# A change to a kernel

A Trainium2 kernel in raw Bass. Each change is traced through the code before it is run; then its result is given, and at the end why.

## The inputs

The reference program's inputs, by name, type and shape:

~~~text
x: float32 [6250, 256]
src: int32 [100000]
dst: int32 [100000]
L0_gnn_W: float32 [512, 256]
L0_gnn_b: float32 [256]
L0_mix_t: float32 [4]
L0_mix_w_qkv: float32 [256, 384]
L0_mix_mem_kv: float32 [2, 4, 32, 4]
L0_mix_w_out: float32 [128, 256]
L0_mix_b_out: float32 [256]
L0_mix_g_out: float32 [256]
L0_mix_g_pre: float32 [256]
L0_ffn_Wr: float32 [256, 8]
L0_ffn_br: float32 [8]
L0_ffn_ln_g: float32 [8, 256]
L0_ffn_ln_b: float32 [8, 256]
L0_ffn_W1: float32 [8, 256, 1024]
L0_ffn_b1: float32 [8, 1024]
L0_ffn_W2: float32 [8, 1024, 256]
L0_ffn_b2: float32 [8, 256]
~~~

## The kernel

This version passes the check below. Parts that the changes do not touch are left out, as marked.

~~~python
from contextlib import ExitStack
import concourse.bass as bass
from concourse import mybir
F32 = mybir.dt.float32
BF16 = mybir.dt.bfloat16
F32R = mybir.dt.float32r
I32 = mybir.dt.int32
U32 = mybir.dt.uint32
ALU = mybir.AluOpType
ACT = mybir.ActivationFunctionType
AX = mybir.AxisListType.X
ds = bass.ds
P = 128
N = 6250
D = 256
DC = D // P
NT = (N + P - 1) // P
# ... lines 18 to 20 left out
EFULL, EREST = EDGES // P, EDGES % P
# ... lines 22 to 24 left out
STEP_BLOCK = 8
PAIRS = STEP_BLOCK // 2
S_GROUP = 4
TILE_BITS = 6
BLOCKS = (EFULL + 1 + (NT - 1) + NT + STEP_BLOCK - 1) // STEP_BLOCK
RT = 6
ACCW = D + 2
# ... lines 32 to 47 left out
class Links:
    def __init__(self, eng, sem):
        self.eng, self.sem, self.count = eng, sem, 0
    def after(self, ins):
        self.count = self.count + 1
        ins.then_inc(self.sem, 1)
        self.eng.wait_ge(self.sem, self.count)
def until(eng, sem, value):
    if isinstance(value, int) and value <= 0:
        return
    eng.wait_ge(sem, value)
def stand_alone(eng, passed):
    eng.sem_inc(passed, 1)
def repeat(eng, links, body, first, end):
    start = links.count if links else 0
    body(first)
    if end - first <= 1:
        return
    per = (links.count - start) if links else 0
    with eng.Fori(first + 1, end) as i:
        if links:
            links.count = start + (i - first) * per if per else start
# ... lines 70 to 75 stand in the diff
    with ctx:
        def sb(name, shape, dt=F32):
            return ctx.enter_context(nc.sbuf_tensor(name, shape, dt))
        def shared(name, shape):
            with nc.sbuf_tensor(name + "_lent", shape, F32) as lent:
                pass
            return lent, sb(name, shape)
        def sem(name):
            return ctx.enter_context(nc.semaphore(name))
# ... lines 85 to 87 left out
        z_d = dram("z_d", (NT * P, D))
# ... lines 89 to 97 left out
        w1s = sb("w1s", [P, EXPERTS * DC * HIDDEN])
# ... lines 99 to 101 left out
        def lend(stage, n):
            at = taken[stage]
            taken[stage] += n
            if stage != "a":
                assert at + n <= EXPERTS * HC * D - LATE
                return w2s[:, LATE + at:LATE + at + n]
            if at + n <= LATE:
                return w2s[:, at:at + n]
            at = max(at, LATE)
            taken[stage] = at + n
            at += NT * KVW - LATE
            assert at + n <= EXPERTS * DC * HIDDEN
            return w1s[:, at:at + n]
        x_all = w1s[:, 0:NT * D].rearrange("p (t d) -> p t d", d=D)
# ... lines 116 to 126 stand in the diff
        mkT = lend("a", HID)[0:MEM]
        mv1 = lend("a", HID + 2)[0:MEM]
        thrL, thrF, Fr, cr, delta, pairs = (lend("a", NT) for _ in range(6))
        pairs = pairs.bitcast(I32)
        Lr = lend("a", NT + 1)
        firstlast = lend("a", 2 * EJ)
        ed_flat = lend("a", EJ * 2 * P)
        ed = ed_flat.bitcast(I32).rearrange("p (j k e) -> p j k e", j=EJ, k=2)
        steps_flat = lend("a", STEPS_J * 2 * P)
# ... lines 136 to 139 left out
        kmax, kmaxb, kmaxrow, ctxs, ctxT = (xn_flat[:, k * HID:(k + 1) * HID] for k in range(5))
        acc, acc_r = shared("acc", [P, NT + 1, ACCW])
        acc_flat = acc[:, :, :].rearrange("p t w -> p (t w)")
        edge_tabs, edge_tabs_r = shared("edge_tabs", [P, 2 * P * STEPS_J])
        srcT, dstT = edge_tabs[:, 0:P * STEPS_J].bitcast(I32), edge_tabs[:, P * STEPS_J:2 * P * STEPS_J]
# ... lines 145 to 150 stand in the diff
        ones_f, before_f, hot, seen, base, ranks, cum = (S_flat[:, k * P:k * P + n] for k, n in enumerate(
            (P, P, BUCKETS, BUCKETS, BUCKETS, BUCKETS, BUCKETS)))
        sort1 = S_flat[:, 7 * P:8 * P]
        edge, at_i = sort1[:, 0:2].bitcast(I32), sort1[:, 2:4].bitcast(I32)
        tile_i, tile_f, pos_f, row_i, row_f, bad_f = (sort1[:, 4 + k:5 + k] for k in range(6))
# ... lines 156 to 162 left out
        iota = sb("iota", [P, P])
        before = sb("before", [P, P], BF16)
# ... lines 165 to 172 left out
        Wr_s = sb("Wr_s", [P, DC, EXPERTS])
# ... lines 174 to 179 left out
        q_s = lend("b", HID)
        qT_s = lend("b", HID)
        o_s = lend("b", D)
        b_s = lend("b", D)
        u_s = lend("b", D)
        bacc = lend("b", HIDDEN)
        bres = lend("b", D)
        b2s = lend("b", D)
        w_qu = lend("b", DC * (HID + D)).rearrange("p (c n) -> p c n", c=DC)
        bg_bc, bo_bc, go_bc, M2, sB = (lend("b", D) for _ in range(5))
        drow_flat = lend("b", P * STEPS_J)[0:1, :]
        drow = drow_flat.rearrange("o (b k) -> o b k", k=STEP_BLOCK)
        packf = o_s[0:1, 0:P * STEPS_J // STEP_BLOCK]
        pack = drow_flat[:, 0:P * STEPS_J // STEP_BLOCK].bitcast(I32)
        cmpb = lend("b", 14 * 32).bitcast(BF16).rearrange("p (j d) -> p j d", j=14)
        sqj = lend("b", D)
        bsplit = lend("b", D // 2).bitcast(BF16)
        bu6 = [lend("c", RT * 2 * D).rearrange("p (t w) -> p t w", w=2 * D) for _ in range(2)]
        h6 = lend("c", RT * D).rearrange("p (t w) -> p t w", w=D)
# ... lines 199 to 202 left out
        def inacc(n, flat=acc_flat):
            moe_at[0] += n
            assert moe_at[0] <= (NT + 1) * ACCW
            return flat[:, moe_at[0] - n:moe_at[0]]
        xe = [inacc(PAYW) for _ in range(2)]
        xeT = [inacc(D) for _ in range(2)]
        w1c = [inacc(DC * HIDDEN) for _ in range(2)]
        b1c = [inacc(HC) for _ in range(2)]
        hT = [G_flat[:, k * HIDDEN:(k + 1) * HIDDEN] for k in range(2)]
        ys = [inacc(D) for _ in range(2)]
        acc_r_flat = acc_r[:, :, :].rearrange("p t w -> p (t w)")
        w2l = [inacc(HC * D, acc_r_flat) for _ in range(2)]
        hhi = [inacc(HIDDEN, acc_r_flat) for _ in range(2)]
        hlo = [S_r[:, :, :, :].rearrange("p a b n -> p (a b n)"), edge_tabs_r[:, 0:HIDDEN]]
        wnext = [inacc(2) for _ in range(2)]
        wnow = [inacc(2) for _ in range(2)]
        nid = [inacc(2)[:, 0:1].bitcast(I32) for _ in range(2)]
# ... lines 220 to 224 left out
        gpre = tiny(DC)
# ... lines 226 to 232 left out
        lng = tiny(EXPERTS * DC)
        lnb = tiny(EXPERTS * DC).rearrange("p (c e) -> p c e", c=DC)
        small2 = sb("small2", [P, 316])
# ... lines 236 to 243 left out
        idx = [tiny2(STEP_BLOCK).bitcast(I32) for _ in range(2)]
# ... lines 245 to 272 left out
        rn, nrm, ss6, ve, sd, rstd6, t2, sd2, r2, dl, e2, w1, w2 = (tiny3(RT) for _ in range(13))
# ... lines 274 to 284 left out
        bank = [ctx.enter_context(nc.psum_tensor(f"bank{i}", [P, 512], F32)) for i in range(8)]
        names = """consts_pool consts_dve weights_in neigh_in dve_links act_links sort_links edges_written edges_in
# ... lines 287 to 289 left out
            s_built p_ready acc_done idx_ready waits_passed
            xa_in kv_mm kv_act kv_dve kmaxT km_ready kmaxrowT kmaxrow_ready mk_exp ek_sub ek_exp ctx_mm
# ... lines 292 to 294 left out
            y_ready nrm_ready ve_ready sd_done h_ready t2_ready sd2_done hT_mm hT_ready
            lg_mm pick_ready e2_ready rank_mm pay_ready scattered
            mtab_cnt mtab_ready mtab_out moetab_in zrows""".split()
        s = {n: sem(n) for n in names}
        pair = {n: [sem(f"{n}{h}") for h in range(2)] for n in (
# ... lines 300 to 306 stand in the diff
        z_t = z_d.rearrange("(t p) d -> p t d", p=P)
        xnT_t = xnT_d.rearrange("t p d -> p t d")
        s_t = s_d.rearrange("t p d -> p t d")
        bu_t = bu_d.rearrange("t p d -> p t d")
        out_t = out.rearrange("(t p) d -> p t d", p=P)
        def units(body_iter, eng, links):
            repeat(eng, links, body_iter, 0, UN)
        def load_w2(eng, first, end, done):
            for e in range(first, end):
                eng.dma_start(w2s_r[:, e * HC * D:(e + 1) * HC * D].bitcast(F32R), w2hi_d[e]).then_inc(done, 16)
        def split(eng, links, hi, lo, v):
            links.after(eng.tensor_copy(hi.bitcast(F32R), v))
            return eng.tensor_tensor(lo.bitcast(F32R), v, hi, ALU.subtract)
# ... lines 320 to 323 left out
        def _(sp):
            def load_x(i):
                for h in range(2):
                    until(sp, pair["x_in"][h], 16 * i)
# ... lines 328 to 335 left out
            sp.dma_start(drow, step_d.rearrange("(o b k) -> o b k", o=1, k=STEP_BLOCK)).then_inc(s["drow_in"], 16)
            def store_unit(i, h, t0, nt):
                sp.wait_ge(pair["s_ready"][h], i + 1)
                sp.dma_start(s_t[:, ds(t0, nt), :], ss[h][:, 0:nt, :]).then_inc(pair["s_out"][h], 16)
                sp.wait_ge(pair["xnT_ready"][h], i + 1)
                sp.dma_start(xnT_t[:, ds(t0, nt), :], xnT[h][:, 0:nt, :]).then_inc(pair["xnT_out"][h], 16)
# ... lines 342 to 344 left out
            def stores(i, first=False):
                store_unit(i, 0, 6 * i, 3)
                if not first:
# ... lines 348 to 351 left out
            repeat(sp, None, stores, 1, UN)
# ... lines 353 to 355 left out
            for h in range(2):
                sp.wait_ge(pair["xnT_out"][h], 16 * (UN + 1 - h))
                sp.wait_ge(pair["s_out"][h], 16 * (UN + 1 - h))
            def load_a(t):
                until(sp, s["kv_mm"], t)
                sp.dma_start(xTs[:, :], xnT_d[ds(t, 1)].rearrange("o p d -> (o p) d")).then_inc(s["xa_in"], 16)
            repeat(sp, None, load_a, 0, NT - 1)
# ... lines 363 to 369 left out
            def io_b(t, first=False, last=False):
                if not last:
# ... lines 372 to 375 left out
                if not first:
# ... lines 377 to 381 left out
            def w1_of(e):
                return (w1s[:, ds(e * (DC * HIDDEN), DC * HIDDEN)].rearrange("p (c n) -> p c n", c=DC),
# ... lines 384 to 388 left out
            def io_split(t, q):
# ... lines 390 to 394 left out
                elif q > 0:
# ... lines 396 to 398 left out
            io_b(0, first=True)
            sp.wait_ge(s["M2_ready"], 1)
            repeat(sp, None, lambda t: io_load(t, *w1_of(t - 1)), 1, SPLIT_AT)
            for q in range(SPLITS):
                repeat(sp, None, lambda t: io_split(t, q), SPLIT_AT + q * EXPERTS, SPLIT_AT + (q + 1) * EXPERTS)
            io_b(SPLIT_END)
            store_split(EXPERTS - 1, SPLITS - 1, EXPERTS * SPLITS - 1)
            repeat(sp, None, io_b, SPLIT_END + 1, NT - 1)
            io_b(NT - 1, last=True)
# ... lines 408 to 411 left out
            def load_u(it, b, turn, nt):
                until(sp, pair["x1_out"][b], 16 * turn)
# ... lines 414 to 417 left out
            def route_io(turn, last=False):
                load_u(2 * turn + 1, 1, turn, RT)
                store_x1(2 * turn, 0, RT)
                load_u(2 * turn + 2, 0, turn + 1, 1 if last else RT)
                store_x1(2 * turn + 1, 1, RT)
            load_u(0, 0, 0, RT)
            sp.wait_ge(s["late_free"], 2)
            repeat(sp, None, route_io, 0, UN // 2 - 1)
# ... lines 426 to 435 left out
            def load_xe(i, h):
                r = sp.value_load(moetab[0:1, ds(2 * i + h, 1)], min_val=0, max_val=PADROW)
                until(sp, pair["xeT_ready"][h], i)
# ... lines 439 to 444 left out
            with sp.Fori(1, MOE_TILES // 2) as i:
# ... lines 446 to 449 left out
        def _(pool):
            def iota_f(ap, pattern, base, mult):
                return pool.iota(ap, pattern=pattern, base=base, channel_multiplier=mult, allow_small_or_imprecise_dtypes=True)
            iota_f(iota[:, :], [[1, P]], 0, 0)
# ... lines 454 to 462 left out
            def add_unit(i, h, t0, nt):
                pool.wait_ge(pair["xn_ready"][h], i + 1)
                until(pool, pair["s_out"][h], 16 * i)
                pool.tensor_tensor(ss[h][:, 0:nt, :], x_all[:, ds(t0, nt), :], xn[h][:, 0:nt, :], ALU.add).then_inc(pair["s_ready"][h], 1)
# ... lines 467 to 469 left out
            def sort_places():
                pool.wait_ge(s["unsorted_ready"], 2)
                with pool.If(pool.value_load(flag[0:1, 0:1], min_val=0, max_val=1) > 0):
                    def place(row):
                        pool.wait_ge(s["row_pos"], row + 1)
                        stand_alone(pool, s["waits_passed"])
                        for k in range(2):
                            pool.indirect_dma_start(out=edges_d.rearrange("r k (e o) -> (r k e) o", o=1),
                                                    out_offset=bass.IndirectOffsetOnAxis(ap=at_i[:, k:k + 1], axis=0),
                                                    in_=edge[:, k:k + 1], in_offset=None).then_inc(s["row_out"], 16)
                    repeat(pool, None, place, 0, EROWS)
                    pool.wait_ge(s["row_out"], 32 * EROWS)
            def step_rows():
                pool.wait_ge(s["ecol_ready"], 1)
                for j in range(STEPS_J):
                    pool.indirect_dma_start(out=steps_e[:, j].rearrange("p k e -> p (k e)"), out_offset=None,
# ... lines 486 to 491 left out
            with pool.Fori(1, UN) as i:
                adds(i)
            add_unit(UN, 0, NT - 1, 1)
            pool.wait_ge(s["tables_ready"], 2)
            for h in range(2):
# ... lines 497 to 520 stand in the diff
                stand_alone(pool, s["waits_passed"])
                for tt in range(nt):
                    for c in range(2):
                        pool.indirect_dma_start(out=bucket_d[:, :],
                                                out_offset=bass.IndirectOffsetOnAxis(ap=posi[0:rows, tt, c:c + 1], axis=0),
# ... lines 526 to 529 left out
            repeat(pool, None, scatters, 0, UN)
            scatters(UN, 1, TAIL, pay_last, posi_last)
            pool.wait_ge(s["mtab_ready"], 1)
            for e in range(EXPERTS):
                pool.indirect_dma_start(out=bucket_d[:, :], out_offset=bass.IndirectOffsetOnAxis(ap=padpos_i[:, e:e + 1], axis=0),
# ... lines 535 to 549 left out
            def add_y(i, h):
                pool.wait_ge(pair["ys_ready"][h], i + 1)
                until(pool, pair["y_add"][1 - h], 16 * (i + h))
                stand_alone(pool, s["waits_passed"])
                pool.indirect_dma_start(out=out[:, :], out_offset=bass.IndirectOffsetOnAxis(ap=nid[h], axis=0),
                                        in_=ys[h], in_offset=None, compute_op=ALU.add).then_inc(pair["y_add"][h], 16)
            def adds_y(i, last=False):
                for h in range(2):
                    if not last:
                        load_w2l(i + 1, h)
                    add_y(i, h)
            repeat(pool, None, adds_y, 0, MOE_TILES // 2 - 1)
            adds_y(MOE_TILES // 2 - 1, True)
        @block.scalar
        def _(act):
# ... lines 565 to 580 left out
            act.dma_start(w_neigh, gnn_W[D:2 * D, :].rearrange("(c p) n -> p c n", p=P)).then_inc(s["neigh_in"], 16)
# ... lines 582 to 585 left out
            def copy_xnT(i, h, nt):
                act.wait_ge(pair["xnT_mm"][h], i + 1)
                until(act, pair["xnT_out"][h], 16 * i)
                until(act, pair["z_mm"][h], i)
                if nt > 2:
                    act.activation(xnT[h][:, 2, :], bank[2 * h + 1][:, 0:D], ACT.Copy)
                n = min(nt, 2)
                act.activation(xnT[h][:, 0:n, :], bank[2 * h][:, 0:n * D].rearrange("p (t d) -> p t d", d=D),
# ... lines 594 to 602 left out
            for to, frm in ((w_qu[:, :, HID:HID + D], gnn_W[0:D, :].rearrange("(c p) n -> p c n", p=P)),
                            (w_qu[:, :, 0:HID], w_qkv[:, 0:HID].rearrange("(c p) n -> p c n", p=P)),
                            (w_kv, w_qkv[:, HID:3 * HID].rearrange("(c p) n -> p c n", p=P)),
                            (bg_bc[:, :], gnn_b.rearrange("(o d) -> o d", o=1).to_broadcast([P, D])),
                            (bo_bc[:, :], b_out.rearrange("(o d) -> o d", o=1).to_broadcast([P, D])),
                            (go_bc[:, :], g_out.rearrange("(o d) -> o d", o=1).to_broadcast([P, D])),
                            (br_bc, br.rearrange("(o d) -> o d", o=1).to_broadcast([P, EXPERTS])),
# ... lines 610 to 616 left out
            with nc.allow_non_contiguous_dma(reason="small parameters, transposed once"):
                for c in range(DC):
                    act.dma_start(gpre[:, c:c + 1], g_pre[c * P:(c + 1) * P].rearrange("(p o) -> p o", o=1)).then_inc(s["weights_in"], 16)
                    act.dma_start(lng.rearrange("p (e c) -> p e c", c=DC)[:, :, c:c + 1],
# ... lines 621 to 624 left out
            assert n_w + 3 * DC + 2 == N_WEIGHTS
            act.wait_ge(s["unsorted_ready"], 2)
            with act.If(act.value_load(flag[0:1, 0:1], min_val=0, max_val=1) > 0):
                act.dma_start(kept_d, edges_d).then_inc(s["edges_kept"], 16)
                act.wait_ge(s["edges_kept"], 16)
                def feed(row):
                    until(act, s["row_out"], 32 * row)
                    with nc.allow_non_contiguous_dma(reason="one edge per partition"):
                        act.dma_start(edge, kept_d[ds(row, 1)].rearrange("o k e -> e (o k)")).then_inc(s["row_in"], 16)
                repeat(act, None, feed, 0, EROWS)
                act.wait_ge(s["row_out"], 32 * EROWS)
                act.dma_start(ed[0:EP], edges_d.rearrange("(p j) k e -> p j k e", j=EJ)).then_inc(s["edges_in_again"], 16)
            repeat(act, None, copies, 1, UN - 1)
# ... lines 638 to 643 left out
            def kv(t):
                act.wait_ge(s["kv_mm"], t + 1)
                act.activation(kv_all[:, ds(t, 1), 0:2 * HID].rearrange("p o w -> p (o w)"), bank[4][:, 0:2 * HID], ACT.Copy,
                               scale=r16[:, ds(t, 1)]).then_inc(s["kv_act"], 1)
            act.wait_ge(s["rstd_ready"], 2)
            repeat(act, None, kv, 0, NT - 1)
            kv(NT - 1)
# ... lines 651 to 655 left out
            repeat(act, None, exp_k, 0, 6)
# ... lines 657 to 664 left out
            def copy_qT(t):
                act.wait_ge(s["qT_mm"], t + 1)
                until(act, s["o_mm"], t)
# ... lines 668 to 681 left out
            repeat(act, L, mix, 1, 24)
            repeat(act, L, mix_and_fold, 24, 40)
            repeat(act, L, mix, 40, NT)
            norm_o(NT - 1)
            def r_relu(it, b, nt=RT):
                for first in range(0, nt, 3):
                    act.wait_ge(s["y_ready"], 2 * it + first // 3 + 1)
                    y = bu6[b][:, first:min(first + 3, nt), D:2 * D]
# ... lines 690 to 700 left out
            def r_hT(it, nt):
                for half in range((nt + 2) // 3):
                    act.wait_ge(s["hT_mm"], 2 * it + half + 1)
                    left = min(nt - 3 * half, 3)
                    if left > 2:
                        act.activation(hT6[:, 3 * half + 2, :], bank[2 * half + 1][:, 0:D], ACT.Copy)
                    n = min(left, 2)
                    act.activation(hT6[:, 3 * half:3 * half + n, :], bank[2 * half][:, 0:n * D].rearrange("p (t d) -> p t d", d=D),
# ... lines 709 to 712 left out
            def route(turn, last=False):
                for b in range(2):
                    it = 2 * turn + b
                    r_sd(it, RT)
                    r_hT(it, RT)
                    r_relu(it + 1, 1 - b, 1 if last and b else RT)
                    r_e2(it, RT)
            r_relu(0, 0)
            repeat(act, L, route, 0, UN // 2 - 1)
# ... lines 722 to 725 left out
            def gelu(i, h):
                for c in range(HC):
                    if c % 4 == 0:
                        act.wait_ge(pair["h_mm"][h], 2 * i + c // 4 + 1)
                    if c == 0:
                        until(act, pair["y_mm"][h], i)
# ... lines 732 to 738 left out
            repeat(act, None, gelus, 0, MOE_TILES // 2)
        @block.vector
        def _(dve):
# ... lines 742 to 745 left out
            dve.memset(G[:, :, D:ACCW], 1.0)
# ... lines 747 to 757 left out
            dve.tensor_scalar(ident[:, :], iota[:, :], pcol, None, ALU.is_equal).then_inc(s["consts_dve"], 1)
            dve.tensor_scalar(before[:, :], iota[:, :], pcol, None, ALU.is_gt)
# ... lines 760 to 774 left out
            def norm_unit(i, h, t0, nt):
# ... lines 776 to 778 left out
                until(dve, pair["xnT_mm"][h], i)
                until(dve, pair["s_ready"][h], i)
# ... lines 781 to 785 left out
            def z_unit(i, h, nt):
                dve.wait_ge(pair["z_mm"][h], i + 1)
                until(dve, pair["z_out"][h], 16 * i)
# ... lines 789 to 793 left out
            def norm_iter(i, first=False, last=False):
                norm_unit(i, 0, 6 * i, 3)
                stats(i + 1, 0, 6 * i + 6, 1 if last else 3)
                if not first:
                    z_unit(i - 1, 0, 3)
                norm_unit(i, 1, 6 * i + 3, 3)
                if not last:
                    stats(i + 1, 1, 6 * i + 9, 3)
                if not first:
# ... lines 803 to 819 left out
            def sort_edges():
# ... lines 821 to 830 left out
                def count(b):
                    SL.after(dve.tensor_scalar(steps_flat[0:EP, 0:EJ * P], tiles, iota[0:EP, ds(b, 1)], None, ALU.is_equal))
                    SL.after(dve.tensor_reduce(hot[0:EP, ds(b, 1)], steps_flat[0:EP, 0:EJ * P], AX, ALU.add))
                repeat(dve, SL, count, 0, BUCKETS)
# ... lines 835 to 839 left out
                def sort_row(row):
# ... lines 841 to 843 left out
                    dve.tensor_scalar(hot, iota[:, 0:BUCKETS], tile_f, None, ALU.is_equal).then_inc(s["row_hot"], 1)
# ... lines 845 to 855 left out
                repeat(dve, SL, sort_row, 0, EROWS)
# ... lines 857 to 891 left out
            norm_iter(0, first=True)
# ... lines 893 to 895 left out
            for c in range(DC):
# ... lines 897 to 899 left out
            repeat(dve, L, norm_iter, 2, UN - 1)
            norm_iter(UN - 1, last=True)
# ... lines 902 to 910 left out
            for k, tab in ((0, srcT), (1, dstT)):
                to = tab[:, :].rearrange("e (p j) -> e j p", j=STEPS_J)
                for half, (j0, j1) in enumerate(((0, 4), (4, 7))):
                    dve.wait_ge(s["stepT_ready"], 2 * k + half + 1)
                    a = dve.tensor_copy(to[:, j0:j1, :], bank[2 * k + half][:, 0:(j1 - j0) * P].rearrange("e (j p) -> e j p", p=P))
# ... lines 916 to 922 left out
            L.after(dve.tensor_scalar(r16[:, :], r16[:, :], TINY, None, ALU.max))
            L.after(dve.reciprocal(r16[:, :], r16[:, :]))
            dve.tensor_scalar(r16[:, :], r16[:, :], float(D) ** 0.5, None, ALU.mult).then_inc(s["rstd_ready"], 1)
            dve.wait_ge(s["tables_ready"], 2)
# ... lines 927 to 932 stand in the diff
            def pair_tile(k):
                return drow[:, :, 2 * k:2 * k + 1].rearrange("o b k -> o (b k)")
            L.after(dve.scalar_tensor_tensor(out=packf, in0=pair_tile(PAIRS - 1), scalar=float(1 << TILE_BITS),
                                             in1=pair_tile(PAIRS - 2), op0=ALU.mult, op1=ALU.add))
            for k in range(PAIRS - 3, -1, -1):
# ... lines 938 to 954 stand in the diff
                        until(dve, s["acc_done"], pair_no)
                        tile = (word >> (TILE_BITS * (k // 2))) & ((1 << TILE_BITS) - 1)
                        tile = nc.s_assert_within(tile, 0, NT, skip_runtime_bounds_check_because="a count of at most NT tiles")
                        to = acc_flat[:, ds(tile * ACCW, ACCW)]
# ... lines 959 to 972 stand in the diff
            L.after(dve.tensor_reduce(km2, kmem, AX, ALU.max))
            L.after(dve.tensor_tensor(km1, km1, km2, ALU.max))
            dve.tensor_copy(kmaxb, km1.to_broadcast([P, HID])).then_inc(s["km_ready"], 1)
            dve.wait_ge(s["kmaxrowT"], 1)
            L.after(dve.tensor_copy(kmaxrow, bank[6][:, 0:P]))
            dve.tensor_tensor(mkT[:, :], mkT[:, :], kmaxrow[0:MEM], ALU.subtract).then_inc(s["kmaxrow_ready"], 1)
            def sub_k(g, nt=8, rows=P):
                until(dve, s["ctx_mm"], g + 0)
                dve.wait_ge(s["kv_act"], NT)
                dve.tensor_tensor(ek[0:rows, 0:nt, :], kv_all[0:rows, ds(8 * g, nt), 0:HID],
# ... lines 983 to 989 stand in the diff
            dve.scalar_tensor_tensor(out=ctxs, in0=bank[5][:, 0:HID], scalar=rS, in1=headmask,
                                     op0=ALU.mult, op1=ALU.mult).then_inc(s["ctx_ready"], 1)
            dve.wait_ge(s["ctxT_mm"], 1)
            dve.tensor_copy(ctxT, bank[6][:, 0:P]).then_inc(s["ctxT_ready"], 1)
# ... lines 994 to 996 left out
            def heads(v):
                return v.rearrange("p (h o) -> p h o", o=1).to_broadcast([P, HEADS, HD])
            def b_q1(t):
# ... lines 1000 to 1003 left out
                until(dve, s["u_out"], 16 * t)
# ... lines 1005 to 1010 left out
            def b_o1(t):
                dve.wait_ge(s["o_mm"], t + 1)
                dve.tensor_tensor(o_s, bank[7][:, 0:D], bo_bc[:, :], ALU.add).then_inc(s["o_evac"], 1)
            def b_o2(t):
                dve.wait_ge(s["o_nrm"], t + 1)
                dve.wait_ge(s["sb_in"], 16 * (t + 1))
                until(dve, s["bu_out"], 16 * t)
                L.after(dve.tensor_scalar(rnB, nrmB, TINY, None, ALU.max))
                L.after(dve.reciprocal(rnB, rnB))
                L.after(dve.scalar_tensor_tensor(out=o_s, in0=o_s, scalar=rnB, in1=go_bc[:, :], op0=ALU.mult, op1=ALU.mult))
                dve.tensor_tensor(b_s, o_s, sB[:, :], ALU.add).then_inc(s["bu_ready"], 1)
            B0 = A2 + 6
            def b_hooks(t, first=False):
                hk = {0: lambda: b_q1(t), 3: lambda: b_q2(t)}
                if not first:
                    hk[1] = lambda: b_o1(t - 1)
                    hk[6] = lambda: b_o2(t - 1)
                return hk
# ... lines 1029 to 1033 left out
            def with_split(hooks):
                def more(t):
                    n = t - SPLIT_AT - 1
                    def split_w2():
                        dve.wait_ge(s["w2raw_in"], 16 * (n + 1))
                        until(dve, s["w2_out"], 32 * n)
                        split(dve, L, w2hi, w2lo, w2raw).then_inc(s["w2_split"], 1)
                    return {**hooks(t), 5: split_w2}
                return more
            def fold_hooks(t):
                hk = b_hooks(t)
                e = t - 16
# ... lines 1046 to 1056 stand in the diff
            for k in range(3):
                to = brows[32 * k:32 * k + EXPERTS, :]
                L.after(dve.tensor_copy(brows[0:EXPERTS, :] if k == 0 else bsplit[0:EXPERTS, :], bres[0:EXPERTS, :]))
                part = brows[0:EXPERTS, :] if k == 0 else bsplit[0:EXPERTS, :]
                if k:
                    dve.tensor_copy(to, part)
                if k < 2:
# ... lines 1064 to 1070 stand in the diff
            L.after(dve.reciprocal(rdeg[:, :], rdeg[:, :]))
            for tt in range(RT):
                dve.memset(pay[:, tt, ID_AT:PAYW], 0.0)
            L.after(dve.memset(padrow, 0.0))
            dve.tensor_scalar(padrow[:, ID_AT:ID_AT + 1], pcol, float(NT * P), None, ALU.add).then_inc(s["late_free"], 1)
            def r_y(it, b, turn, nt=RT):
                dve.wait_ge(pair["bu_in"][b], 16 * (turn + 1))
# ... lines 1078 to 1111 left out
            def r_pick(it, nt, rows):
                dve.wait_ge(s["lg_mm"], it + 1)
                L.after(dve.tensor_tensor(lg[:, 0:nt, :], bank[6][:, 0:nt * EXPERTS].rearrange("p (t e) -> p t e", e=EXPERTS),
                                          br_bc.rearrange("p (o e) -> p o e", o=1).to_broadcast([P, nt, EXPERTS]), ALU.add))
# ... lines 1116 to 1124 left out
                i8 = iota8.rearrange("p (o e) -> p o e", o=1).to_broadcast([P, nt, EXPERTS])
                dve.tensor_tensor(oh1[:, 0:nt, :], i8, ixf[:, 0:nt, 0:1].to_broadcast([P, nt, EXPERTS]), ALU.is_equal)
                L.after(dve.tensor_tensor(oh2[:, 0:nt, :], i8, ixf[:, 0:nt, 1:2].to_broadcast([P, nt, EXPERTS]), ALU.is_equal))
# ... lines 1128 to 1131 left out
            def r_place(it, nt, pay=pay, posi=posi):
                dve.wait_ge(s["sd2_done"], it + 1)
                if nt == RT:
                    until(dve, s["scattered"], 16 * 2 * RT * it)
# ... lines 1136 to 1143 left out
                L.after(dve.tensor_tensor(rk[:, 0:nt, :], bank[5][:, 0:nt * EXPERTS].rearrange("p (t e) -> p t e", e=EXPERTS),
                                          eoff.rearrange("p (o e) -> p o e", o=1).to_broadcast([P, nt, EXPERTS]), ALU.add))
# ... lines 1146 to 1155 left out
                def per_row(v):
                    return v[:, 0:nt].rearrange("p (t o) -> p t o", o=1).to_broadcast([P, nt, EXPERTS])
# ... lines 1158 to 1161 left out
            def route(turn, last=False):
                for b in range(2):
                    it = 2 * turn + b
                    r_x1(it, b, RT)
                    r_h(it, b, RT)
                    r_y(it + 1, 1 - b, turn + b, 1 if last and b else RT)
# ... lines 1168 to 1170 left out
            repeat(dve, L, route, 0, UN // 2 - 1)
# ... lines 1172 to 1193 left out
            for e in range(EXPERTS):
                a = dve.tensor_scalar(sel[0:96, e, :], pm[0:96].to_broadcast([96, P]), float(e), None, ALU.is_equal)
# ... lines 1196 to 1202 left out
            def first_layer(i, h):
                e = dve.value_load(moetab[0:1, ds(P + 2 * i + h, 1)], min_val=0, max_val=EXPERTS - 1)
                until(dve, pair["h_mm"][h], 2 * i)
                dve.tensor_copy(w1c[h], w1s[:, ds(e * (DC * HIDDEN), DC * HIDDEN)])
                until(dve, pair["gelu"][h], 2 * i)
# ... lines 1208 to 1214 left out
            def weigh(i, h):
                dve.wait_ge(pair["y_mm"][h], i + 1)
                until(dve, pair["y_add"][h], 16 * i)
# ... lines 1218 to 1225 left out
            def moe(i, first=False, last=False):
                for h in range(2):
                    if not last:
                        e = first_layer(i + 1, h)
                    split_h(i, h)
                    if h == 1:
                        weigh(i, 0)
                        if not last:
                            step_on(i, 0)
                    elif not first:
                        weigh(i - 1, 1)
                        step_on(i - 1, 1)
                    if not last:
                        rows(i + 1, h, e)
            moe(0, first=True)
            repeat(dve, L, moe, 1, MOE_TILES // 2 - 1)
            moe(MOE_TILES // 2 - 1, last=True)
            weigh(MOE_TILES // 2 - 1, 1)
        @block.tensor
        def _(pe):
            pe.wait_ge(s["consts_dve"], 2)
            def turn_unit(i, h, nt):
                pe.wait_ge(pair["xn_ready"][h], i + 1)
                until(pe, pair["xnT_ready"][h], i)
                for tt in range(nt):
                    for c in range(DC):
# ... lines 1252 to 1254 left out
            def z_unit(i, h, nt, after_counts=False):
                pe.wait_ge(pair["xnT_ready"][h], i + 1)
                until(pe, pair["z_ready"][h], i)
                if after_counts:
                    pe.wait_ge(s["ecol_ready"], 1)
                for tt in range(nt):
                    for c in range(DC):
                        m = pe.matmul(bank[4 + 2 * h + tt // 2][:, (tt % 2) * D:(tt % 2 + 1) * D], xnT[h][:, tt, c * P:(c + 1) * P],
                                      w_neigh[:, c, :], start=(c == 0), stop=(c == DC - 1))
# ... lines 1264 to 1276 left out
            with pe.If(pe.value_load(flag[0:1, 0:1], min_val=0, max_val=1) > 0):
# ... lines 1278 to 1283 left out
                repeat(pe, None, rank_row, 0, EROWS)
# ... lines 1285 to 1289 left out
            repeat(pe, None, ln_iter, 1, UN)
# ... lines 1291 to 1295 left out
            for k in range(2):
                for half, (j0, j1) in enumerate(((0, 4), (4, 7))):
                    for j in range(j0, j1):
                        m = pe.transpose(bank[2 * k + half][:, (j - j0) * P:(j - j0 + 1) * P], steps_f[:, j, k, :], ident[:, :])
                    m.then_inc(s["stepT_ready"], 1)
# ... lines 1301 to 1317 stand in the diff
                pe.wait_ge(s["xa_in"], 16 * (t + 1))
                until(pe, s["kv_act"], t)
                for c in range(DC):
# ... lines 1321 to 1327 stand in the diff
            pe.wait_ge(s["km_ready"], 1)
            pe.transpose(bank[6][:, 0:P], kmaxb, ident[:, :]).then_inc(s["kmaxrowT"], 1)
            pe.wait_ge(s["mk_exp"], 1)
            pe.matmul(bank[5][:, 0:HID + 2], mkT[:, :], mv1[:, :], start=True, stop=False, skip_group_check=True)
            def ctx_mm(g, nt=8, rows=P, last=False):
                pe.wait_ge(s["ek_exp"], g + 1)
                if isinstance(g, int):
                    pe.wait_ge(s["kv_act"], NT)
                for j in range(nt):
                    m = pe.matmul(bank[5][:, 0:HID + 2], ek[0:rows, j, :],
                                  kv_all[0:rows, ds(8 * g + j, 1), HID:KVW].rearrange("p o w -> p (o w)"),
# ... lines 1339 to 1345 stand in the diff
            pe.wait_ge(s["ctxT_ready"], 1)
            pe.matmul(bank[7][:, 0:D], ctxT, w_outs, start=True, stop=True).then_inc(s["M2_mm"], 1)
            pe.wait_ge(s["M2_ready"], 1)
            def qu(t):
                pe.wait_ge(s["xb_in"], 16 * (t + 1))
                until(pe, s["qu_evac"], t)
                for c in range(DC):
                    m = pe.matmul(bank[4][:, 0:HID + D], xTs[:, c * P:(c + 1) * P], w_qu[:, c, :], start=(c == 0), stop=(c == DC - 1))
# ... lines 1354 to 1357 left out
            def mix_out(t):
                pe.wait_ge(s["qT_sb"], t + 1)
                until(pe, s["o_evac"], t)
                pe.matmul(bank[7][:, 0:D], qT_s, M2[:, :], start=True, stop=True).then_inc(s["o_mm"], 1)
            def bfold(e, n):
                until(pe, s["bf_evac"], 2 * e + n)
                for c in range(DC):
                    m = pe.matmul(bank[5][0:EXPERTS, :], lnb[:, c, :], w1s[:, ds((e * DC + c) * HIDDEN + n * 512, 512)],
                                  start=(c == 0), stop=(c == DC - 1))
                m.then_inc(s["bf_mm"], 1)
            B0 = A2 + 6
            def b_hooks(t):
                return {-1: lambda: qu(t), 5: lambda: turn_q(t), 7: lambda: mix_out(t)}
            def fold_hooks(t):
                hk = b_hooks(t)
                e = t - 16
# ... lines 1374 to 1390 stand in the diff
                    pe.wait_ge(s["h_ready"], 2 * it + half + 1)
                    for tt in range(3 * half, min(3 * half + 3, nt)):
                        at = (tt - 3 * half) % 2 * D
                        for c in range(DC):
                            m = pe.transpose(bank[2 * half + (tt - 3 * half) // 2][:, at + c * P:at + (c + 1) * P],
                                             h6[:, tt, c * P:(c + 1) * P], ident[:, :])
                    m.then_inc(s["hT_mm"], 1)
            def r_logits(it, nt=RT):
                for half in range((nt + 2) // 3):
                    pe.wait_ge(s["hT_ready"], 2 * it + half + 1)
                    for tt in range(3 * half, min(3 * half + 3, nt)):
                        for c in range(DC):
                            m = pe.matmul(bank[6][:, tt * EXPERTS:(tt + 1) * EXPERTS], hT6[:, tt, c * P:(c + 1) * P], Wr_s[:, c, :],
                                          start=(c == 0), stop=(c == DC - 1))
# ... lines 1405 to 1418 left out
            repeat(pe, None, route, 0, UN)
# ... lines 1420 to 1426 left out
            def turn_x(i, h):
                pe.wait_ge(pair["xe_in"][h], 16 * (i + 1))
                until(pe, pair["xeT_ready"][h], i)
                for c in range(DC):
                    m = pe.transpose(bank[4 + h][:, c * P:(c + 1) * P], xe[h][:, c * P:(c + 1) * P], ident[:, :])
                m.then_inc(pair["xeT_mm"][h], 1)
            def layer1(i, h):
                pe.wait_ge(pair["w1c_ready"][h], i + 1)
                pe.wait_ge(pair["xeT_ready"][h], i + 1)
                until(pe, pair["gelu"][h], 2 * i)
                for c in range(HC):
                    for k in range(DC):
                        m = pe.matmul(bank[2 * h + c // 4][:, (c % 4) * P:(c % 4 + 1) * P], w1c[h][:, k * HIDDEN + c * P:k * HIDDEN + (c + 1) * P],
                                      xeT[h][:, k * P:(k + 1) * P], start=(k == 0), stop=(k == DC - 1))
                    if c % 4 == 3:
                        m.then_inc(pair["h_mm"][h], 1)
            def layer2(i, h):
                e = pe.value_load(moetab[0:1, ds(P + 2 * i + h, 1)], min_val=0, max_val=EXPERTS - 1)
                to = bank[6 + h][:, 0:D]
                until(pe, pair["ys_ready"][h], i)
# ... lines 1447 to 1460 left out
            def moe(i, last=False):
                layer1(i, 1)
                if not last:
                    turn_x(i + 1, 0)
                layer2(i, 0)
                if not last:
# ... lines 1467 to 1469 left out
            repeat(pe, None, moe, 0, MOE_TILES // 2 - 1)
# ... lines 1471 to 1490 left out
~~~

## The check

Each version is built for the chip and then run in the instruction-level simulator with its race detector on. The run must end, and the outputs must be finite and agree with the reference within bounds. A version can fail by a data race, a semaphore race, a deadlock, NaN or inf, wrong values, a read of memory that it has not written, or a refusal by the build. The simulator fills memory that was never written with NaN and refuses most reads of bytes that still belong to an earlier tile.

## Change 1, to the kernel above

~~~diff
--- before.py
+++ after.py
@@ -70,6 +70,17 @@
         body(i)
     if links:
         links.count = start + (end - first) * per
+def blocks(eng, links, body, first, end):
+    if first % 2 and first < end:
+        body(first, 1, first // 2)
+        first += 1
+    if end - first > 1:
+        def two(turn):
+            body(2 * turn, 0, turn)
+            body(2 * turn + 1, 1, turn)
+        repeat(eng, links, two, first // 2, end // 2)
+    if (end - first) % 2:
+        body(end - 1, 0, end // 2)
 def build_program(nc, x, src, dst, gnn_W, gnn_b, w_qkv, mem_kv, w_out, b_out, g_out, g_pre,
                   Wr, br, ln_g, ln_b, W1, b1, W2, b2, out):
     ctx = ExitStack()
@@ -116,11 +127,12 @@
         kv_all = w1s[:, 0:NT * KVW].rearrange("p (t w) -> p t w", w=KVW)
         xn_flat = lend("a", 6 * D)
         xn = [xn_flat[:, 3 * D * h:3 * D * (h + 1)].rearrange("p (t d) -> p t d", d=D) for h in range(2)]
-        xnT = [lend("a", 3 * D).rearrange("p (t d) -> p t d", d=D) for _ in range(2)]
         zs_flat = lend("a", 6 * D)
         zs = [zs_flat[:, 3 * D * h:3 * D * (h + 1)].rearrange("p (t d) -> p t d", d=D) for h in range(2)]
-        ss = [lend("a", 3 * D).rearrange("p (t d) -> p t d", d=D) for _ in range(2)]
-        w_neigh = lend("a", DC * D).rearrange("p (c d) -> p c d", c=DC)
+        ring = lend("a", 12 * D + DC * D)
+        xnT = [ring[:, 3 * D * h:3 * D * (h + 1)].rearrange("p (t d) -> p t d", d=D) for h in range(2)]
+        ss = [ring[:, 3 * D * h:3 * D * (h + 1)].rearrange("p (t d) -> p t d", d=D) for h in range(2, 4)]
+        w_neigh = ring[:, 12 * D:12 * D + DC * D].rearrange("p (c d) -> p c d", c=DC)
         w_kv = lend("a", DC * 2 * HID).rearrange("p (c d) -> p c d", c=DC)
         headmask = lend("a", HID)
         w_outs = lend("a", D)
@@ -145,6 +157,9 @@
         G = sb("G", [P, STEP_BLOCK, ACCW])
         S, S_r = shared("S", [P, 2, S_GROUP, P])
         S_flat = S[:, :, :, :].rearrange("p a b n -> p (a b n)")
+        GW = STEP_BLOCK * ACCW
+        G_half = [G, ring[:, 0:GW].rearrange("p (k w) -> p k w", w=ACCW)]
+        S_half = [S, ring[:, GW:GW + 2 * S_GROUP * P].rearrange("p (a b n) -> p a b n", a=2, b=S_GROUP)]
         G_flat = G[:, :, :].rearrange("p k w -> p (k w)")
         junk = S_flat
         BUCKETS = NT + 1
@@ -300,7 +315,7 @@
             "x_in", "var_ready", "ln_sd", "xn_ready", "s_ready", "xnT_mm", "xnT_ready", "z_mm", "z_ready", "z_out", "xnT_out", "s_out",
             "bu_in", "x1_out",
             "xe_in", "xeT_mm", "xeT_ready", "w1c_ready", "h_mm", "gelu", "h_split", "w2l_in", "y_mm", "ys_ready", "y_add")}
-        g_in = [sem(f"g_in{k}") for k in range(STEP_BLOCK)]
+        g_in = [[sem(f"g_in{h}{k}") for k in range(STEP_BLOCK // S_GROUP)] for h in range(2)]
         UN = 8
         SCATTERED = 16 * 2 * NT
         x_t = x[0:(NT - 1) * P, :].rearrange("(t p) d -> p t d", p=P)
@@ -497,24 +512,33 @@
                 pool.wait_ge(pair["z_out"][h], 16 * (UN + 1 - h))
             def copy_idx(b, half):
                 pool.tensor_copy(idx[half], srcT[:, ds(STEP_BLOCK * b, STEP_BLOCK)]).then_inc(s["idx_ready"], 1)
-            def gather_block(b, half, last=False):
+            def gather_block(b, half, turn, last=False):
                 pool.wait_ge(s["idx_ready"], b + 1)
                 for k in range(STEP_BLOCK):
-                    until(pool, s["p_ready"], STEP_BLOCK * (b - 1) + k + 1)
+                    if k % S_GROUP == 0:
+                        until(pool, s["p_ready"], STEP_BLOCK * (b - 2) + k + S_GROUP)
                     if k == STEP_BLOCK - 1 and not last:
+                        for q in range(STEP_BLOCK // S_GROUP):
+                            until(pool, g_in[1 - half][q], 16 * S_GROUP * (turn + half))
                         copy_idx(b + 1, 1 - half)
-                    else:
+                    elif k % S_GROUP == 0:
                         stand_alone(pool, s["waits_passed"])
-                    pool.indirect_dma_start(out=G[:, k, 0:D], out_offset=None, in_=z_d[:, :],
+                    pool.indirect_dma_start(out=G_half[half][:, k, 0:D], out_offset=None, in_=z_d[:, :],
                                             in_offset=bass.IndirectOffsetOnAxis(ap=idx[half][:, k:k + 1], axis=0)
-                                            ).then_inc(g_in[k], 16)
+                                            ).then_inc(g_in[half][k // S_GROUP], 16)
+            for h in range(2):
+                pool.wait_ge(pair["xnT_out"][h], 16 * (UN + 1 - h))
+                pool.wait_ge(pair["s_out"][h], 16 * (UN + 1 - h))
             copy_idx(0, 0)
-            gather_block(0, 0)
-            with pool.Fori(0, BLOCKS // 2 - 1) as i:
-                gather_block(2 * i + 1, 1)
-                gather_block(2 * i + 2, 0)
-            gather_block(BLOCKS - 1, 1, True)
+            gather_block(0, 0, 0)
+            gather_block(1, 1, 0)
+            gather_block(2, 0, 1)
+            with pool.Fori(1, BLOCKS // 2 - 1) as i:
+                gather_block(2 * i + 1, 1, i)
+                gather_block(2 * i + 2, 0, i + 1)
+            gather_block(BLOCKS - 1, 1, BLOCKS // 2 - 1, True)
             pool.wait_ge(s["w2_out"], 32 * EXPERTS * SPLITS)
+            pool.wait_ge(s["p_ready"], STEP_BLOCK * BLOCKS)
             load_w2(pool, 0, EXPERTS // 2, s["w2_in"])
             def scatters(it, nt=RT, rows=P, pay=pay, posi=posi):
                 pool.wait_ge(s["pay_ready"], it + 1)
@@ -927,6 +951,9 @@
             dve.wait_ge(s["rstd_ready"], 2)
             for h in range(2):
                 dve.wait_ge(pair["s_ready"][h], UN + 1 - h)
+                dve.wait_ge(pair["xnT_out"][h], 16 * (UN + 1 - h))
+                dve.wait_ge(pair["s_out"][h], 16 * (UN + 1 - h))
+            dve.memset(G_half[1][:, :, D:ACCW], 1.0)
             dve.memset(kmax, -3e38)
             dve.memset(kv_all[:, :, 2 * HID:KVW], 1.0).then_inc(s["consts_dve"], 1)
             dve.wait_ge(s["drow_in"], 16)
@@ -938,17 +965,17 @@
                 L.after(dve.scalar_tensor_tensor(out=packf, in0=packf, scalar=float(1 << TILE_BITS), in1=pair_tile(k),
                                                  op0=ALU.mult, op1=ALU.add))
             L.after(dve.tensor_copy(pack, packf))
-            def build_S(group, slot):
-                dve.tensor_tensor(S[:, slot, :, :], iota[:, :].rearrange("p (o n) -> p o n", o=1).to_broadcast([P, S_GROUP, P]),
+            def build_S(group, half, slot):
+                dve.tensor_tensor(S_half[half][:, slot, :, :], iota[:, :].rearrange("p (o n) -> p o n", o=1).to_broadcast([P, S_GROUP, P]),
                                   dstT[:, ds(S_GROUP * group, S_GROUP)].rearrange("p (g o) -> p g o", o=1).to_broadcast([P, S_GROUP, P]),
                                   ALU.is_equal).then_inc(s["s_built"], 1)
-            def walk(i, hooks={}):
+            def walk(i, half, hooks={}):
                 word = dve.value_load(pack[0:1, ds(i, 1)])
                 for k in range(STEP_BLOCK):
                     step = STEP_BLOCK * i + k
                     if k % S_GROUP == 0:
-                        until(dve, s["p_ready"], step)
-                        build_S(2 * i + k // S_GROUP + 1, (k // S_GROUP + 1) % 2)
+                        until(dve, s["p_ready"], step - S_GROUP)
+                        build_S(2 * i + k // S_GROUP + 2, 1 - half, k // S_GROUP)
                     if k % 2:
                         pair_no = PAIRS * i + k // 2
                         dve.wait_ge(s["p_ready"], step + 1)
@@ -959,14 +986,15 @@
                         dve.tensor_tensor(to, to, bank[k // 2][:, 0:ACCW], ALU.add).then_inc(s["acc_done"], 1)
                     if k in hooks:
                         hooks[k]()
-            build_S(0, 0)
+            build_S(0, 0, 0)
+            build_S(1, 0, 1)
             dve.wait_ge(s["consts_pool"], 2)
             def kmax_tile(t, rows=P):
                 dve.wait_ge(s["kv_act"], t + 1)
                 until(dve, s["kv_dve"], t)
                 dve.tensor_tensor(kmax[0:rows], kv_all[0:rows, ds(t, 1), 0:HID].rearrange("p o w -> p (o w)"), kmax[0:rows],
                                   ALU.max).then_inc(s["kv_dve"], 1)
-            repeat(dve, L, lambda i: walk(i, {7: lambda: kmax_tile(i)}), 0, NT - 1)
+            blocks(dve, L, lambda i, h, turn: walk(i, h, {7: lambda: kmax_tile(i)}), 0, NT - 1)
             kmax_tile(NT - 1, TAIL)
             dve.wait_ge(s["kmaxT"], 1)
             dve.tensor_reduce(km1, bank[6][:, 0:P], AX, ALU.max)
@@ -983,7 +1011,7 @@
                                   kmaxrow[0:rows].rearrange("p (o d) -> p o d", o=1).to_broadcast([rows, nt, HID]),
                                   ALU.subtract).then_inc(s["ek_sub"], 1)
             A2 = NT - 1
-            repeat(dve, L, lambda i: walk(i, {0: lambda: sub_k(i - A2)}), A2, A2 + 6)
+            blocks(dve, L, lambda i, h, turn: walk(i, h, {0: lambda: sub_k(i - A2)}), A2, A2 + 6)
             sub_k(6, 1, TAIL)
             dve.wait_ge(s["ctx_mm"], 7)
             L.after(dve.reciprocal(rS, bank[5][:, HID:HID + 1]))
@@ -1046,11 +1074,11 @@
                 hk[4] = lambda: (until(dve, s["bf_evac"], 2 * e), b_fold(e, 0))
                 hk[7] = lambda: b_fold(e, 1)
                 return hk
-            walk(B0, b_hooks(0, True))
+            walk(B0, B0 % 2, b_hooks(0, True))
             for first, end, hooks in ((1, SPLIT_AT + 1, b_hooks), (SPLIT_AT + 1, 16, with_split(b_hooks)), (16, 24, with_split(fold_hooks)),
                                       (24, SPLIT_END + 1, with_split(b_hooks)), (SPLIT_END + 1, NT, b_hooks)):
-                repeat(dve, L, lambda t: walk(t + B0, hooks(t)), first, end)
-            walk(B0 + NT, {1: lambda: b_o1(NT - 1), 6: lambda: b_o2(NT - 1)})
+                blocks(dve, L, lambda i, h, turn: walk(i, h, hooks(i - B0)), B0 + first, B0 + end)
+            walk(B0 + NT, (B0 + NT) % 2, {1: lambda: b_o1(NT - 1), 6: lambda: b_o2(NT - 1)})
             dve.wait_ge(s["b1_mm"], 1)
             dve.tensor_copy(b1T[:, :].rearrange("p (e c) -> p c e", c=HC), bank[5][:, 0:HC * EXPERTS].rearrange("p (c e) -> p c e", e=EXPERTS))
             L.after(dve.tensor_copy(bres[0:EXPERTS, :], b2s[0:EXPERTS, :]))
@@ -1064,7 +1092,7 @@
                     L.after(dve.tensor_tensor(bres[0:EXPERTS, :], bres[0:EXPERTS, :], part, ALU.subtract))
             dve.wait_ge(s["bu_out"], 16 * NT)
             dve.memset(picked[:, :, :], 0.0).then_inc(s["late_free"], 1)
-            repeat(dve, L, walk, B0 + NT + 1, BLOCKS)
+            blocks(dve, L, lambda i, h, turn: walk(i, h), B0 + NT + 1, BLOCKS)
             dve.wait_ge(s["acc_done"], PAIRS * BLOCKS)
             deg = acc[:, 0:NT, D:D + 1].rearrange("p t o -> p (t o)")
             L.after(dve.tensor_scalar(rdeg[:, :], deg, 1.0, None, ALU.max))
@@ -1301,17 +1329,17 @@
             z_unit(UN, 0, 1)
             pe.wait_ge(pair["z_ready"][0], UN + 1)
             pe.wait_ge(s["tables_ready"], 2)
-            def walk(i, hooks={}):
+            def walk(i, half, turn, hooks={}):
                 if -1 in hooks:
                     hooks[-1]()
                 for k in range(STEP_BLOCK):
                     step = STEP_BLOCK * i + k
-                    pe.wait_ge(g_in[k], 16 * (i + 1))
                     if k % S_GROUP == 0:
+                        pe.wait_ge(g_in[half][k // S_GROUP], 16 * S_GROUP * (turn + 1))
                         pe.wait_ge(s["s_built"], 2 * i + k // S_GROUP + 1)
                     if k % 2 == 0:
                         until(pe, s["acc_done"], PAIRS * (i - 1) + k // 2 + 1)
-                    pe.matmul(bank[k // 2][:, 0:ACCW], S[:, k // S_GROUP, k % S_GROUP, :], G[:, k, :], start=(k % 2 == 0), stop=(k % 2 == 1)).then_inc(s["p_ready"], 1)
+                    pe.matmul(bank[k // 2][:, 0:ACCW], S_half[half][:, k // S_GROUP, k % S_GROUP, :], G_half[half][:, k, :], start=(k % 2 == 0), stop=(k % 2 == 1)).then_inc(s["p_ready"], 1)
                     if k in hooks:
                         hooks[k]()
             def kv(t):
@@ -1321,7 +1349,7 @@
                     m = pe.matmul(bank[4][:, 0:2 * HID], xTs[:, c * P:(c + 1) * P], w_kv[:, c, :], start=(c == 0), stop=(c == DC - 1))
                 m.then_inc(s["kv_mm"], 1)
             pe.wait_ge(s["consts_dve"], 4)
-            repeat(pe, None, lambda i: walk(i, {6: lambda: kv(i)}), 0, NT - 1)
+            blocks(pe, None, lambda i, h, turn: walk(i, h, turn, {6: lambda: kv(i)}), 0, NT - 1)
             kv(NT - 1)
             pe.wait_ge(s["kv_dve"], NT)
             pe.transpose(bank[6][:, 0:P], kmax, ident[:, :]).then_inc(s["kmaxT"], 1)
@@ -1339,7 +1367,7 @@
                                   start=False, stop=last, skip_group_check=True)
                 m.then_inc(s["ctx_mm"], 1)
             A2 = NT - 1
-            repeat(pe, None, lambda i: walk(i, {7: lambda: ctx_mm(i - A2)}), A2, A2 + 6)
+            blocks(pe, None, lambda i, h, turn: walk(i, h, turn, {7: lambda: ctx_mm(i - A2)}), A2, A2 + 6)
             ctx_mm(6, 1, TAIL, True)
             pe.wait_ge(s["ctx_ready"], 1)
             pe.transpose(bank[6][:, 0:P], ctxs, ident[:, :]).then_inc(s["ctxT_mm"], 1)
@@ -1374,17 +1402,17 @@
                 hk[3] = lambda: bfold(e, 0)
                 hk[6] = lambda: bfold(e, 1)
                 return hk
-            repeat(pe, None, lambda t: walk(t + B0, b_hooks(t)), 0, 16)
+            blocks(pe, None, lambda i, h, turn: walk(i, h, turn, b_hooks(i - B0)), B0, B0 + 16)
             pe.wait_ge(s["w1_in"], 16 * EXPERTS)
-            repeat(pe, None, lambda t: walk(t + B0, fold_hooks(t)), 16, 24)
-            repeat(pe, None, lambda t: walk(t + B0, b_hooks(t)), 24, NT)
-            walk(B0 + NT)
+            blocks(pe, None, lambda i, h, turn: walk(i, h, turn, fold_hooks(i - B0)), B0 + 16, B0 + 24)
+            blocks(pe, None, lambda i, h, turn: walk(i, h, turn, b_hooks(i - B0)), B0 + 24, B0 + NT)
+            walk(B0 + NT, (B0 + NT) % 2, (B0 + NT) // 2)
             pe.wait_ge(s["bf_evac"], 2 * EXPERTS)
             for c in range(HC):
                 m = pe.matmul(bank[5][:, c * EXPERTS:(c + 1) * EXPERTS], bacc[0:EXPERTS, c * P:(c + 1) * P], ident[0:EXPERTS, 0:EXPERTS],
                               start=True, stop=True)
             m.then_inc(s["b1_mm"], 1)
-            repeat(pe, None, walk, B0 + NT + 1, BLOCKS)
+            blocks(pe, None, lambda i, h, turn: walk(i, h, turn), B0 + NT + 1, BLOCKS)
             pe.wait_ge(s["acc_done"], PAIRS * BLOCKS)
             def r_turn(it, nt=RT):
                 for half in range((nt + 2) // 3):
~~~

### Trace

**Step 1. Hunks in order.**
- `blocks` is new and splits a block range by parity.
- `ring = lend("a", 12*D + DC*D)` now holds `xnT`, `ss` and `w_neigh`.
- `G_half` and `S_half` are new; their second halves lie in `ring`.
- `g_in` becomes `[half][quarter]`, 4 semaphores.
- Pool: `gather_block` takes `turn`, with new p_ready, g_in, xnT_out and s_out waits, and a p_ready wait before `load_w2`.
- DVE: waits on xnT_out and s_out, a memset of the ones columns, `build_S(group, half, slot)`, and a walk that builds one block ahead.
- PE: `walk(i, half, turn)` waits on `g_in[half][q]`. All walk loops go through `blocks`.

**Step 2. `blocks` parity.** Range 0..48 (NT=49): `first` is even, so `repeat` runs turns 0..23, blocks 0..47. `end-first` is even and no tail follows. Range 48..54 gives turns 24..26. DVE range 55..: `body(55, 1, 27)`, then turns from 28. For an odd `end`, `body(end-1, 0, end//2)` has turn (end-1)/2, since `end-1` is even. The single walks are 54 (half 0) and 103 (half 1, turn 51). Half always equals i%2 on both engines. The link count in `repeat` measures `per` over both bodies of `two`, so it stays exact.

**Step 3. Ring layout.** Size 12·256+512 = 3584 floats. xnT is 0..1536, ss is 1536..3072, w_neigh is 3072..3584. GW = 8·258 = 2064. G half 1 is 0..2064 and S half 1 is 2064..3088. It fits, and it touches the first 16 floats of `w_neigh`.

**Step 4. Can `ring` spill into w1s, which W1 overwrites during the walks?** The two 512-wide `bfold` calls give HIDDEN 1024 and HC 8, and `iota8` points to 8 experts, so w2s is 16384 floats. The first half loaded by `load_w2` ends at 8192. It runs beside the stage "c" buffers, which need LATE ≥ 8192. `ring` starts after xn and zs, at 3072, and ends at 6656, if no unseen lend "a" precedes it. It stays in w2s and the stage total is unchanged.

**Step 5. Who else touches the ring when DVE and Pool first write it?** Pool wrote ss and SP stored it: both engines wait `pair["s_out"]` for 16·(9-h), the full totals 144 and 128. ACT wrote xnT: its store waits xnT_ready, and both engines wait the full `xnT_out`. PE read xnT and w_neigh in `z_unit`: DVE's own `z_unit` waits `z_mm`, and Pool's `z_out` wait implies z_ready after z_mm. The skill's DMA page asks for the full increment, and each total is the last value that semaphore reaches. All earlier users are ordered.

**Step 6. The ones columns.** `dve.memset(G_half[1][:, :, D:ACCW], 1.0)` writes columns 256..257 of each row, and the gathers write 0..255, so the two are disjoint. Does PE see the memset? A later DVE memset carries the `consts_dve` increment and PE waits for 4. The Trainium skill's PSUM page gives the VectorE queue as strict FIFO and engine-attached increments as firing on completion. The later memset's increment comes behind the earlier one, and much DVE work precedes block 1 as well: block 1 needs s_built 3, issued after the memset.

**Step 7. S slots.** Initial builds: group 0 to half 0 slot 0, group 1 to half 0 slot 1. Walk 0 builds groups 2 and 3 into half 1, with limits -4 and 0, both skipped; that half is unused so far. Walk 1: k=0 waits p_ready 4, so block 0 steps 0..3 are done before half 0 slot 0 is rewritten; k=4 waits 8. Middle walk 50 waits 396 and 400, block 49's quarters. PE waits `2*i + k//4 + 1`; for block 1 that is 3 and 4, matching the order of builds. The last walk builds groups 2·BLOCKS and 2·BLOCKS+1, ending at column 8·BLOCKS+8. The old last group ended at 8·BLOCKS+4 within 896, hence BLOCKS ≤ 111 and the new end is at most 896. In range.

**Step 8. Did slot 1 of S become writable earlier?** `build_S(1, 0, 1)` now precedes the consts_pool wait. `build_S(0,...)` already ran there with iota and dstT. Slot 1 covers base, ranks, cum and sort1. PE and Pool finished with those in the sorting stage, whose results fed the edge tables before `tables_ready`. The sort's inner lines are partly left out.

**Step 9. G slots and g_in.** Each quarter has four gathers, 64 per turn. Blocks 0 and 1 need no p_ready. Block 2 waits 4 at k=0 and 8 at k=4, exactly when PE has finished block 0's quarters. The loop covers blocks 3..BLOCKS-2, then BLOCKS-1 with turn BLOCKS/2-1. PE waits 64·(turn+1). Can turn t+1's gathers fill turn t's count? They are issued only after p_ready shows that PE read that quarter, hence past its wait. Exact.

**Step 10. idx reuse.** At k=7 of block b, `idx[1-half]` is overwritten; block b-1 read it. The wait is 64·(turn+half). Block 1: g_in[0] ≥ 64, block 0 complete. Block 2 (turn 1, half 0): g_in[1] ≥ 64, block 1 complete. Block 3 (turn 1, half 1): 128 on half 0, block 2 complete. No later gathers on those semaphores are in flight then, and both quarters are waited for. That covers the removed protection.

**Step 11. Deadlock?** Inside `gather_block`, Pool waits only on its own index copy, on gathers already issued or on PE two blocks back. PE block i needs S from walk i-1, which itself needs p_ready at most 8(i-1). The accumulator waits are unchanged. The new p_ready 8·BLOCKS wait depends on gathers already issued and on DVE walks. No cycle appears.

**Step 12. End of the ring's life.** `load_w2` writes w2s_r[0:8192] over the ring after p_ready reaches 8·BLOCKS. The last build into S half 1 is in walk BLOCKS-2 and is consumed by PE before that. The final walk writes half 0, the separate tensor S. Closed.

**Step 13. Symbolic hooks.** The first call of each range passes an int, so the zero-value skips remain, for example `32*n` at n=0. `i - B0` is affine in `turn`. Two `value_load`s per loop body match what `moe` does. The operands are plain SBUF views, legal for DVE, PE and Pool DMA.

**Step 14. Weighing.** The riskiest access is the gather and build into `ring`, closed by the full xnT_out and s_out waits at its start and the p_ready 8·BLOCKS wait at its end. What remains is an unseen alias of `ss`, `xnT` or `w_neigh` by name in the left-out lines; none is printed. The forecast is that the check passes.

Verdict before the run: it passes the check (chance of passing: 86 in 100).

### Result

The version passed the check. It also gave the right result on a Trainium2 chip.

## Why change 1 passed

A near version failed with a data race:

~~~text
RaceCondition: Single-core race (core 0)
WRITE(small2) without proper synchronization with prior op READ(small2) that updates g_in00 to 16, but this WRITE only waited on g_in00 >= 0.
Prior Instruction I-870 :  PL DMACopy out=[dt.float32@G_set:[[2064, 128], [1, 256]]] in=[dt.float32@z_d_set:[[256, 6272], [1, 256]], dt.int32@small2_set+63:[[316, 128], [1, 1]], R[Pool_last_index_868]] queue=qPoolDynamic mode=Copy oob_is_err=True cce_op=AluOpType.bypass single_packet=False ant_dge_precooked=False  update:S[g_in00]+=16
Current Instruction I-918 :  PL TensorCopy out=[dt.int32@small2_set+63:[[316, 128], [1, 8]]] in=[dt.int32@edge_tabs_lent_set+16:[[1792, 128], [1, 8]]]  update:S[idx_ready]++1
~~~

From that version to this one:

~~~diff
--- before.py
+++ after.py
@@ -513,5 +513,5 @@
             def copy_idx(b, half):
                 pool.tensor_copy(idx[half], srcT[:, ds(STEP_BLOCK * b, STEP_BLOCK)]).then_inc(s["idx_ready"], 1)
-            def gather_block(b, half, last=False):
+            def gather_block(b, half, turn, last=False):
                 pool.wait_ge(s["idx_ready"], b + 1)
                 for k in range(STEP_BLOCK):
@@ -519,4 +519,6 @@
                         until(pool, s["p_ready"], STEP_BLOCK * (b - 2) + k + S_GROUP)
                     if k == STEP_BLOCK - 1 and not last:
+                        for q in range(STEP_BLOCK // S_GROUP):
+                            until(pool, g_in[1 - half][q], 16 * S_GROUP * (turn + half))
                         copy_idx(b + 1, 1 - half)
                     elif k % S_GROUP == 0:
@@ -529,11 +531,11 @@
                 pool.wait_ge(pair["s_out"][h], 16 * (UN + 1 - h))
             copy_idx(0, 0)
-            gather_block(0, 0)
-            gather_block(1, 1)
-            gather_block(2, 0)
+            gather_block(0, 0, 0)
+            gather_block(1, 1, 0)
+            gather_block(2, 0, 1)
             with pool.Fori(1, BLOCKS // 2 - 1) as i:
-                gather_block(2 * i + 1, 1)
-                gather_block(2 * i + 2, 0)
-            gather_block(BLOCKS - 1, 1, True)
+                gather_block(2 * i + 1, 1, i)
+                gather_block(2 * i + 2, 0, i + 1)
+            gather_block(BLOCKS - 1, 1, BLOCKS // 2 - 1, True)
             pool.wait_ge(s["w2_out"], 32 * EXPERTS * SPLITS)
             pool.wait_ge(s["p_ready"], STEP_BLOCK * BLOCKS)
~~~

The place most easily broken is the reuse of `idx`. In the passing kernel, `until(pool, s["p_ready"], STEP_BLOCK * (b - 1) + k + 1)` at k = 7 meant that PE had consumed all eight steps of block b-1. Every gather that read `idx[1 - half]` had therefore completed before `copy_idx(b + 1, 1 - half)`. With two G halves, the wait looks back to block b-2 and says nothing of block b-1. The new `until(pool, g_in[1 - half][q], 16 * S_GROUP * (turn + half))`, for both q, restores that order.

The near version lacks only these waits and the `turn` argument they need. I-870 reads one column at small2+63, writes G and raises g_in00 to 16: the first gather of block 0. I-918 writes eight columns at small2+63 from edge_tabs_lent+16, which is srcT column 8·2: `copy_idx(2, 0)` inside `gather_block(1, 1)`. There the p_ready bounds are 0 or less and skipped, hence "only waited on g_in00 >= 0". The passing version waits for 64 on g_in00 and g_in01, four gathers of 16 each.

The deciding rule, that the gather's index read counts as open until its semaphore wait, comes from the message. That only the full count shows a DMA finished is the Trainium skill's DMA page. The near version was not run on a chip.

The trace in hindsight. The forecast was right. Step 10 decided it: blocks 1, 2 and 3 wait for 64, 64 and 128 on the other half, and the near version's message shows the race those waits prevent. Step 14 named the gather and build into `ring` as riskiest; the failure shown lay in `idx`.

Step 11 is false in "which itself needs p_ready at most 8(i-1)". The group for `k == 4` is issued in walk i-1 after that walk's k = 3 pair wait, `step + 1` = 8(i-1)+4. No cycle follows, since those steps belong to block i-1.

Step 4 rested on LATE, and step 8 on left-out sort lines. The pass settles step 4's doubt for the simulator, and step 8's only as far as the sort lines ran; the chip gave the right result in its run.

To carry over. When a gather target is doubled and its consumer wait moves back one block, check every other buffer that the old wait protected, here the index columns, and require the full count of the gathers that read them before they are rewritten.
